# A change to a kernel

A Trainium2 kernel in raw Bass. Each change is traced through the code before it is run; then its result is given, and at the end why.

## The inputs

From the reference program:

~~~python
kernel_name = 'mk_xattn_ffn_d1_seqx_r8_af38a8'
~~~

The reference program's inputs, by name, type and shape:

~~~text
x: float32 [16, 256, 128]
ctx_1024: float32 [16, 1601, 128]
L0_xattn_q_w: float32 [128, 128]
L0_xattn_q_b: float32 [128]
L0_xattn_k_w: float32 [128, 128]
L0_xattn_k_b: float32 [128]
L0_xattn_v_w: float32 [128, 128]
L0_xattn_v_b: float32 [128]
L0_xattn_o_w: float32 [128, 128]
L0_xattn_o_b: float32 [128]
L0_ffn_router_w: float32 [8, 128]
L0_ffn_w1: float32 [8, 128, 512]
L0_ffn_w2: float32 [8, 512, 128]
~~~

## The kernel

This version passes the check below. Parts that the changes do not touch are left out, as marked.

~~~python
from contextlib import ExitStack
import numpy as np
import concourse.bass as bass
from concourse import mybir
F32 = mybir.dt.float32
F32R = mybir.dt.float32r
BF16 = mybir.dt.bfloat16
I32 = mybir.dt.int32
U32 = mybir.dt.uint32
ALU = mybir.AluOpType
ACT = mybir.ActivationFunctionType
AX = mybir.AxisListType.X
P = 128
BATCHES = 16
TOKENS = 256
CONTEXT = 1601
DIM = 128
HEADS = 16
HD = DIM // HEADS
BLOCK = 64
TILES = TOKENS // P
GROUPS = HEADS // 4
UNITS = GROUPS * TILES
EXPERTS = 8
HIDDEN = 512
ALL = BATCHES * TOKENS
CAPACITY = int(1.25 * ALL * 2 / EXPERTS) + 1
QUEUE = 1344
INIT_P = 64
INIT_R = QUEUE // INIT_P
USED = 1284
ROW = DIM + 2
EPS = 1e-5
MASKED = -1e30
FAR = float(1 << 20)
PARTS = 3
PAIRS = 6
FLAG_ROW = PAIRS * HD
MAX_ROWS = FLAG_ROW + 1
CONST_ROWS = P - FLAG_ROW
MASK_ROW = 64
KEY_TILE = [0, 0, 1, 2]
CHUNKS = [512, 512, USED - 1024]
FC = HIDDEN // P
IDENT, COSQ, SINQ, COSK, SINK = 0, P, P + TOKENS, P + 2 * TOKENS, P + 3 * TOKENS
EXPERT = P + 4 * TOKENS
LIMIT = EXPERT + 8
START = LIMIT + 8
TOK = START + 8
CONSTS = TOK + 2
WQ, WQR, WK, WKR, WV, WO, WR = (n * DIM for n in range(7))
WEIGHTS = WR + EXPERTS
def build(nc, x, ctx_in, weights, col_bias, row_bias, consts, consts16, q_rows, k_rows, w1, w2, out):
    scr_q = nc.dram_tensor("q_scratch", [2, MASK_ROW, HEADS * TOKENS], BF16).ap()
    scr_k = nc.dram_tensor("k_scratch", [2, FLAG_ROW, HEADS * TOKENS], BF16).ap()
    scr_m = nc.dram_tensor("maxima_scratch", [2, 2, 2, 16 * P], BF16).ap()
    queues = nc.dram_tensor("queues", [EXPERTS * QUEUE, ROW], F32).ap()
    es = ExitStack()
    with es:
        def sb(name, shape, dt=F32):
            return es.enter_context(nc.sbuf_tensor(name, shape, dt))
        def two(name, shape, dt=F32):
            return [sb(f"{name}{n}", shape, dt) for n in range(2)]
        def sem(name):
            return es.enter_context(nc.semaphore(name))
        bank = [es.enter_context(nc.psum_tensor(f"bank{n}", [P, 512], F32)) for n in range(8)]
        cst = sb("cst", [P, CONSTS])
        cst16 = sb("cst16", [P, 3 * P], BF16)
        wts = sb("wts", [P, WEIGHTS])
        cbias = sb("cbias", [P, 5])
        rbias = sb("rbias", [P, DIM])
        ident = cst[:, IDENT:IDENT + P]
        ident16, earlier16, ones16 = (cst16[:, n * P:(n + 1) * P] for n in range(3))
        count = sb("count", [P, EXPERTS])
        tok = sb("tok", [P, TILES])
        half_neg = sb("half_neg", [P, TILES])
        xin = two("xin", [P, TILES, DIM])
        cin = two("cin", [P, TILES, DIM])
        xn1 = two("xn1", [P, TILES, DIM])
        stats1 = sb("stats1", [P, TILES, 6])
        mv1 = sb("mv1", [P, TILES, 2])
        var1 = sb("var1", [P, TILES])
        rstd1 = sb("rstd1", [P, TILES])
        xcT = two("xcT", [P, 2 * TOKENS])
        straight = sb("straight", [P, 2, TOKENS])
        turned = sb("turned", [P, 2, TOKENS])
        qk = sb("qk", [P, 2, TOKENS])
        rest = sb("rest", [P, 2, TOKENS])
        parts = sb("parts", [P, PARTS, 2, TOKENS], BF16)
        v_sb = two("v_sb", [P, 3, HEADS, 32])
        maxima = two("maxima", [P, HEADS, TILES])
        max_parts = two("max_parts", [P, 2, 8, TILES], BF16)
        maxT = two("maxT", [2 * 8 * TILES, P], BF16)
        probs = two("probs", [P, 512])
        csb = two("csb", [P, GROUPS, TOKENS])
        recip = two("recip", [P, HEADS])
        ctxn = sb("ctxn", [P, TILES, DIM])
        ctxT = sb("ctxT", [P, TOKENS])
        xres = two("xres", [P, TILES, DIM])
        x1 = two("x1", [P, TILES, DIM])
        stats2 = sb("stats2", [P, TILES, 6])
        mv2 = sb("mv2", [P, TILES, 2])
        var2 = sb("var2", [P, TILES])
        rstd2 = sb("rstd2", [P, TILES])
        rows = two("rows", [P, 2, TILES, ROW])
        base = two("base", [P, TILES, DIM])
# ... lines 107 to 111 left out
        top_index = sb("top_index", [P, TILES, 8], U32)
        chosen = sb("chosen", [P, 2, TILES, EXPERTS])
        both16 = sb("both16", [P, TILES, EXPERTS], BF16)
        place = sb("place", [P, TILES, EXPERTS])
        over = sb("over", [P, TILES, EXPERTS])
        place2 = sb("place2", [P, TILES, EXPERTS])
        picked = sb("picked", [P, 2, TILES, EXPERTS])
        index = two("index", [P, 2 * TILES], I32)
        mask_rows = sb("mask_rows", [P, 3, TOKENS], BF16)
        empty = sb("empty", [INIT_P, INIT_R, ROW])
        xs = two("xs", [P, 11, ROW])
        row_gate = two("row_gate", [P, 11])
        row_token = two("row_token", [P, 11], I32)
        w1raw = two("w1raw", [P, HIDDEN])
        w2raw = two("w2raw", [P, FC, DIM])
        w1p = two("w1p", [P, 2, HIDDEN], F32R)
        w2p = two("w2p", [P, 2, FC, DIM], F32R)
        xTp = two("xTp", [P, 2, 512], F32R)
        yT = two("yT", [P, 512])
        ys = two("ys", [P, 4, DIM])
        with ExitStack() as packs:
            def pack_buffers(name, shape):
                return [packs.enter_context(nc.sbuf_tensor(f"{name}{n}", shape, BF16)) for n in range(2)]
            q_pack = pack_buffers("q_pack", [P, HEADS, TOKENS])
            k_pack = pack_buffers("k_pack", [P, 2, HEADS, TOKENS])
        hid = two("hid", [P, FC, 512])
        hidp = two("hidp", [P, 2, FC, 512], F32R)
        S = {}
        for name in """consts_in masks_in pack_rows_in masks_made vbias_mm obias_s x_in c_in init_made init_out dump_out v_ones counted half_set
            stats1_s mv1_s var1_s rstd1_s xn1_s xt_mm xct_s q_mm k_mm roped_q roped_k qk_s part1 rest_s part2 part3
            scr_w packed0 packed1 a_mm max_s mparts mt_mm mt_s mscr_w m_packed0 m_packed1 v_mm v_s b_mm prob_s pv_mm csb_s
            ct_mm rec_s norm_s ctxt_mm ctxt_s y_mm xr_in xrb_s x1_s stats2_s mv2_s var2_s rstd2_s xn2_s
            rowcopy_s base_s tok_s base_out0 base_out1 xn2t_mm xn2t_s logit_mm top_s exp_gate gate_s both_s prefix_mm ranked
            router indexed past_dve past_pool past_sp scattered0 scattered1
            xs_in tags_s w_in w_hi w_lo xt2_mm xt_hi xt_lo up_mm silu_s h_hi h_lo down_mm yt_s yt_mm ys_s added0 added1 added2""".split():
            S[name] = sem(name)
        block = es.enter_context(nc.Block())
        def after(eng, name, per, batch, n=None):
            n = per if n is None else n
            if isinstance(batch, int):
                if batch >= BATCHES:
                    batch, n = BATCHES - 1, per
                if batch * per + n <= 0:
                    return
            eng.wait_ge(S[name], batch * per + n)
        def after_same(eng, name, per, par, pair, ahead):
            n = pair + (par + ahead) // 2
            if not isinstance(n, int) or n >= 0:
                eng.wait_ge(S[f"{name}{(par + ahead) % 2}"], n * per + per)
        CONST_LOADS = 5 * 16
        PACK_ROWS = 6 * 16
        ROUTER = 9
        def apart(eng, name):
            eng.sem_inc(S[name], 1)
        def on(batch):
            return not isinstance(batch, int) or 0 <= batch < BATCHES
        FIRST, LOOP, END, LAST = -4, 2, 10, 18
        def steps(eng, body):
            for k in range(FIRST, LOOP):
                body(k, k % 2, k // 2)
            with eng.Fori(0, (END - LOOP) // 2) as n:
                body(n * 2 + LOOP, 0, n + LOOP // 2)
                body(n * 2 + (LOOP + 1), 1, n + LOOP // 2)
            for k in range(END, LAST):
                body(k, k % 2, k // 2)
        EX_LOOP, EX_END = 1, 7
        def experts(eng, body):
            body(0, 0)
            with eng.Fori(0, (EX_END - EX_LOOP) // 2) as n:
                body(n * 2 + EX_LOOP, 1)
                body(n * 2 + (EX_LOOP + 1), 0)
            body(7, 1)
        NCH = len(CHUNKS)
        def chunk_done(eng, name, per, e, c, n=None):
            n = per if n is None else n
            v = (e * NCH + c) * per + n
            if isinstance(e, int) and v <= 0:
                return
            eng.wait_ge(S[name], v)
        def added_all(eng, e):
            for c in range(NCH):
                eng.wait_ge(S[f"added{c}"], e * (16 * len(tiles_of(c))))
        def tiles_of(c):
            return [(4 * c + t, t * P, min(P, CHUNKS[c] - t * P)) for t in range(-(-CHUNKS[c] // P))]
        @block.sync
        def _(sp):
            def load_x(j, par):
# ... lines 199 to 203 left out
                apart(sp, "past_sp")
                sp.dma_start(xin[par][:], x[j, :, :].rearrange("(t p) c -> p t c", p=P)).then_inc(S["x_in"], 16)
            def load_context(j, par):
                if not on(j):
                    return
                after(sp, "xt_mm", 1, j - 1)
                apart(sp, "past_sp")
                sp.dma_start(cin[par][:], ctx_in[j, 0:TOKENS, :].rearrange("(t p) c -> p t c", p=P)).then_inc(S["c_in"], 16)
            load_x(0, 0)
            load_context(0, 0)
            sp.dma_start(cst[:], consts).then_inc(S["consts_in"], 16)
            sp.dma_start(wts[:], weights).then_inc(S["consts_in"], 16)
            sp.dma_start(cbias[:], col_bias).then_inc(S["consts_in"], 16)
            sp.dma_start(rbias[:], row_bias.unsqueeze(0).to_broadcast([P, DIM])).then_inc(S["consts_in"], 16)
            sp.dma_start(cst16[:], consts16).then_inc(S["consts_in"], 16)
            sp.dma_start(mask_rows[MASK_ROW:P, 0, :], q_rows[MASK_ROW - FLAG_ROW:, :]).then_inc(S["masks_in"], 16)
            sp.dma_start(mask_rows[MASK_ROW:P, 1:3, :], k_rows[MASK_ROW - FLAG_ROW:, :, :]).then_inc(S["masks_in"], 16)
            load_x(1, 1)
            for n in range(2):
                sp.dma_start(scr_q[n, FLAG_ROW:MASK_ROW, :].rearrange("r (h t) -> r h t", h=HEADS),
                             q_rows[0:MASK_ROW - FLAG_ROW, :].unsqueeze(1).to_broadcast(
                                 [MASK_ROW - FLAG_ROW, HEADS, TOKENS])).then_inc(S["pack_rows_in"], 16)
                for v in range(2):
                    sp.dma_start(k_pack[n][FLAG_ROW:MASK_ROW, v, :, :],
                                 k_rows[0:MASK_ROW - FLAG_ROW, v, :].unsqueeze(1).to_broadcast(
                                     [MASK_ROW - FLAG_ROW, HEADS, TOKENS])).then_inc(S["pack_rows_in"], 16)
            def empty_queues(first, last):
                for e in range(first, last):
                    sp.dma_start(queues[e * QUEUE:(e + 1) * QUEUE, :].rearrange("(p r) c -> p r c", p=INIT_P),
                                 empty[:]).then_inc(S["init_out"], 16)
            load_context(1, 1)
            sp.wait_ge(S["init_made"], 2)
            sp.dma_start(out[ALL:ALL + QUEUE, :].rearrange("(p r) c -> p r c", p=INIT_P),
                         empty[:, :, 0:DIM]).then_inc(S["dump_out"], 16)
            empty_queues(0, 2)
            REST_OF_QUEUES = [(2, 4), (4, 6), (6, 7), (7, 8)]
            def parts_out(j, par, s):
                if not on(j):
                    return
                to = (scr_q, scr_k)[s][par, 0:FLAG_ROW, :].rearrange("(n d) (h t) -> (d h) n t", n=PAIRS, h=HEADS)
                if s == 0:
                    for half in range(2):
                        after(sp, f"packed{half}", 32, j - 2)
                        apart(sp, "past_sp")
                    after(sp, "part3", 1, j)
                    apart(sp, "past_sp")
                    for part, at, times in ((0, 0, 3), (1, 3, 2), (2, 5, 1)):
                        sp.dma_start(to[:, at:at + times, :],
                                     parts[:, part, 0, :].unsqueeze(1).to_broadcast([P, times, TOKENS])
                                     ).then_inc(S["scr_w"], 16)
                else:
                    for at, run in ((0, 3), (3, 2), (5, 1)):
                        sp.dma_start(to[:, at:at + run, :], parts[:, 0:run, 1, :]).then_inc(S["scr_w"], 16)
            def pack(j, par, half):
                if not on(j):
# ... lines 259 to 277 left out
            def maxima_in(j, par, half):
# ... lines 279 to 281 left out
                sp.dma_start(q_pack[par][MAX_ROWS:MAX_ROWS + 2, 8 * half:8 * half + 8, :].rearrange("p h t -> p (h t)"),
                             scr_m[par, half]).then_inc(S[f"m_packed{half}"], 16)
            def body(k, par, pair):
                other = 1 - par
                if isinstance(k, int) and k == -2:
                    sp.wait_ge(S["pack_rows_in"], PACK_ROWS)
                pack(k + 1, other, 1)
                maxima_out(k, par, 1)
                parts_out(k + 2, par, 0)
                maxima_in(k, par, 1)
                parts_out(k + 2, par, 1)
                if not (isinstance(k, int) and k == FIRST):
                    if not (isinstance(k, int) and k == FIRST + 1):
                        load_context(k + 4, par)
                    load_x(k + 5, other)
                maxima_out(k + 1, other, 0)
                pack(k + 2, par, 0)
                if on(k - 2):
                    after(sp, "base_s", 1, k - 2)
                    sp.dma_start(out[bass.ds((k - 2) * TOKENS, TOKENS), :].rearrange("(t p) c -> p t c", p=P),
                                 base[par][:]).then_inc(S[f"base_out{par}"], 16)
                maxima_in(k + 1, other, 0)
                if on(k):
                    after(sp, "x1_s", 1, k - 2)
                    apart(sp, "past_sp")
                    after(sp, "xrb_s", 1, k - 1)
                    apart(sp, "past_sp")
                    sp.dma_start(xres[par][:], x[k, :, :].rearrange("(t p) c -> p t c", p=P)).then_inc(S["xr_in"], 16)
                if isinstance(k, int) and -2 <= k < LOOP:
                    empty_queues(*REST_OF_QUEUES[k + 2])
            steps(sp, body)
            def load_expert(e, par):
                if isinstance(e, int) and e >= EXPERTS:
                    return
                if not isinstance(e, int) or e >= 2:
                    sp.wait_ge(S["tags_s"], (e - 1) * 4)
                    apart(sp, "past_sp")
                chunk_done(sp, "xt2_mm", 1, e - 1, 0)
                apart(sp, "past_sp")
                start = e * QUEUE
                sp.dma_start(xs[par][:, 0:10, :],
                             queues[bass.ds(start, 10 * P), :].rearrange("(p t) c -> p t c", t=10)).then_inc(S["xs_in"], 16)
                sp.dma_start(xs[par][0:USED - 10 * P, 10, :],
                             queues[bass.ds(start + 10 * P, USED - 10 * P), :]).then_inc(S["xs_in"], 16)
            def load_weights(e, par):
                if isinstance(e, int) and e >= EXPERTS:
                    return
                if not isinstance(e, int) or e >= 2:
                    sp.wait_ge(S["w_lo"], (e - 1) * 2)
                    apart(sp, "past_sp")
                if not isinstance(e, int) or e >= 1:
                    sp.wait_ge(S["w_hi"], e * 2)
                    apart(sp, "past_sp")
                sp.dma_start(w1raw[par][:], w1[e, :, :]).then_inc(S["w_in"], 16)
                sp.dma_start(w2raw[par][:], w2[e, :, :].rearrange("(c f) h -> f c h", f=P)).then_inc(S["w_in"], 16)
            load_weights(0, 0)
            for n in range(2):
                sp.wait_ge(S[f"scattered{n}"], BATCHES // 2 * 2 * TILES * 16)
            load_expert(0, 0)
            def body2(e, par):
                load_weights(e + 1, 1 - par)
                load_expert(e + 1, 1 - par)
            experts(sp, body2)
            sp.wait_ge(S["init_out"], 16 * EXPERTS)
            sp.wait_ge(S["dump_out"], 16)
            for n in range(2):
                sp.wait_ge(S[f"base_out{n}"], 16 * BATCHES // 2)
            added_all(sp, EXPERTS)
        @block.tensor
        def _(pe):
            def mm(o, l, r, start=True, stop=True):
                return nc.tensor.matmul(o, l, r, start=start, stop=stop)
            ab, bb, cb = bank[0:2], bank[2:4], bank[4]
            m0, m1, m2 = bank[5:8]
            def readers(k, *waits):
                for name, per, batch, n in (waits if isinstance(k, int) else waits[-1:]):
                    after(pe, name, per, batch, n)
            def in_turn(n, this, before):
                return before[n:] + this[:n]
# ... lines 361 to 454 left out
            def context_across(k, par, t):
                j = k - 1
                if on(j):
# ... lines 458 to 462 left out
                    last.then_inc(S["ct_mm"], 1)
            def body(k, par, pair):
                if isinstance(k, int) and k == -1:
                    pe.wait_ge(S["obias_s"], 1)
                for u in range(UNITS):
                    scores_by_key(k, par, u)
                    if u < UNITS - 1:
                        scores_by_query(k + 1, 1 - par, u + 1)
                    else:
                        if isinstance(k, int) and -2 <= k < 0:
                            pe.wait_ge(S["masks_made"], 3 * (k + 3))
                        scores_by_query(k + 2, par, 0)
                    if u == 0:
# ... lines 476 to 499 left out
                    if u == 5:
# ... lines 501 to 506 left out
                        if on(k - 2):
# ... lines 508 to 512 left out
                            mm(m0[:, 16:24], ones16, b[:, 0:8], True, False)
                            mm(m0[:, 16:24], ones16, b[:, 8:16], False, True).then_inc(S["prefix_mm"], 1)
                    if u == 6 and on(k - 1):
                        m2_read(k, 3)
# ... lines 517 to 522 left out
                    else:
                        weigh_values(k, par, u - 1)
            pe.wait_ge(S["consts_in"], CONST_LOADS)
            mm(cb[:, 0:DIM], cbias[:, 4:5].to_broadcast([P, P]), wts[:, WO:WO + DIM]).then_inc(S["vbias_mm"], 1)
            steps(pe, body)
            up, downs, xt, yt = bank[0:4], (bank[4], bank[7]), bank[5], bank[6]
            def rows_across(e, par, c):
                c0 = e * NCH + c
                if c == 0:
                    if isinstance(e, int) and e >= EXPERTS:
                        return
                    pe.wait_ge(S["xs_in"], e * 32 + 32)
                chunk_done(pe, "xt_hi", 1, e, c - 1)
                chunk_done(pe, "xt_lo", 1, e, c - 1)
                for t, col, n in tiles_of(c):
                    last = nc.tensor.transpose(xt[:, col:col + n], xs[par][0:n, t, 0:DIM], ident[0:n, 0:n])
                last.then_inc(S["xt2_mm"], 1)
            def hidden(e, par, c, sp_):
                n = CHUNKS[c]
                chunk_done(pe, "xt_lo", 1, e, c)
                if c == 0:
                    pe.wait_ge(S["w_lo"], 2 * e + 2)
                for f in range(FC):
                    chunk_done(pe, "h_hi", FC, e, c - 1, f + 1)
                    for i, (a, b) in enumerate(((0, 0), (1, 0), (0, 1))):
                        last = mm(up[f][:, 0:n], w1p[par][:, a, f * P:(f + 1) * P], xTp[sp_][:, b, 0:n], i == 0, i == 2)
                    last.then_inc(S["up_mm"], 1)
            def out_of_hidden(e, par, c, sp_):
                n = CHUNKS[c]
                down = downs[sp_]
                chunk_done(pe, "yt_s", 1, e, c - 2)
                for f in range(FC):
                    chunk_done(pe, "h_lo", FC, e, c, f + 1)
                    for i, (a, b) in enumerate(((0, 0), (1, 0), (0, 1))):
                        last = mm(down[:, 0:n], w2p[par][:, a, f, :], hidp[sp_][:, b, f, 0:n],
                                  f == 0 and i == 0, f == FC - 1 and i == 2)
                last.then_inc(S["down_mm"], 1)
            def results_across(e, c, sp_):
                chunk_done(pe, "yt_s", 1, e, c)
                chunk_done(pe, "ys_s", 1, e, c - 1)
                for t, col, n in tiles_of(c):
                    last = nc.tensor.transpose(yt[0:n, (col // P) * DIM:(col // P + 1) * DIM], yT[sp_][:, col:col + n], ident)
                last.then_inc(S["yt_mm"], 1)
            def body2(e, par):
                first = isinstance(e, int) and e == 0
                for c in range(NCH):
                    s = (e_par(par) + c) % 2
                    hidden(e, par, c, s)
                    if c < NCH - 1:
                        rows_across(e, par, c + 1)
                    else:
                        rows_across(e + 1, 1 - par, 0)
                    if c >= 1:
                        out_of_hidden(e, par, c - 1, 1 - s)
                    elif not first:
                        out_of_hidden(e - 1, 1 - par, NCH - 1, 1 - s)
                    if c >= 2:
                        results_across(e, c - 2, s)
                    elif not first:
                        results_across(e - 1, c + 1, s)
            def e_par(par):
                return par * NCH
# ... lines 585 to 613 left out
            def body(k, par, pair):
                copy_maxima(k, 1)
                exponentials(k, par, 0)
                if isinstance(k, int) and k == -1:
                    act.wait_ge(S["v_ones"], 4)
                if on(k + 1):
                    after(act, "v_mm", 1, k + 1)
                    after(act, "pv_mm", UNITS, k - 1)
                    nc.scalar.copy(v_sb[1 - par][:, :, :, 0:HD],
                                   m0[:, 0:3 * P].rearrange("p (a h c) -> p a h c", a=3, c=HD)).then_inc(S["v_s"], 1)
                copy_sums(k - 1, 1 - par, 1)
                exponentials(k, par, 1)
                if on(k + 3):
                    after(act, "xt_mm", 1, k + 3)
                    after(act, "v_mm", 1, k + 1)
                    nc.scalar.copy(xcT[1 - par][:], m1[:]).then_inc(S["xct_s"], 1)
                exponentials(k, par, 2)
                if on(k - 2):
                    after(act, "xn2t_mm", 1, k - 2)
                    after(act, "logit_mm", 1, k - 3)
                    nc.scalar.copy(xn2T[:], m2[:, 0:TOKENS]).then_inc(S["xn2t_s"], 1)
                if on(k - 2):
                    after(act, "xn2_s", 2, k - 2)
                    nc.scalar.copy(rows[par][:, 1, :, 0:DIM], rows[par][:, 0, :, 0:DIM]).then_inc(S["rowcopy_s"], 1)
                exponentials(k, par, 3)
                copy_maxima(k + 1, 0)
                exponentials(k, par, 4)
                copy_sums(k, par, 0)
                if on(k - 2):
                    after(act, "top_s", 1, k - 2)
                    nc.scalar.activation(ediff[:], diff[:], ACT.Exp).then_inc(S["exp_gate"], 1)
                exponentials(k, par, 5)
                if on(k - 1):
                    after(act, "ctxt_mm", 1, k - 1)
                    after(act, "y_mm", 1, k - 2)
                    nc.scalar.copy(ctxT[:], m1[:, 0:TOKENS]).then_inc(S["ctxt_s"], 1)
                exponentials(k, par, 6)
                if on(k + 3):
                    after(act, "qk_s", 1, k + 3)
                    after(act, "scr_w", 96, k + 2)
                    nc.scalar.copy(parts[:, 0, :, :], qk[:]).then_inc(S["part1"], 1)
                exponentials(k, par, 7)
                if on(k + 3):
                    after(act, "rest_s", 1, k + 3)
                    nc.scalar.copy(parts[:, 1, :, :], rest[:]).then_inc(S["part2"], 1)
# ... lines 659 to 679 left out
            def body2(e, par):
                first = isinstance(e, int) and e == 0
                for c in range(NCH):
                    s = (par * NCH + c) % 2
                    for f in range(FC):
                        if f == 2:
                            if c < NCH - 1:
                                split_rows(e, c + 1, 1 - s)
                            else:
                                split_rows(e + 1, 0, 1 - s)
                        chunk_done(act, "up_mm", FC, e, c, f + 1)
                        chunk_done(act, "h_lo", FC, e, c - 2, f + 1)
                        nc.scalar.activation(hid[s][:, f, 0:CHUNKS[c]], up[f][:, 0:CHUNKS[c]], ACT.Silu
                                             ).then_inc(S["silu_s"], 1)
                        if f == 0:
                            chunk_done(act, "down_mm", 1, e, c - 2)
                        nc.scalar.activation(hidp[s][:, 0, f, 0:CHUNKS[c]], up[f][:, 0:CHUNKS[c]], ACT.Silu
                                             ).then_inc(S["h_hi"], 1)
                    if c >= 1:
                        copy_results(e, c - 1, 1 - s)
                    elif not first:
                        copy_results(e - 1, NCH - 1, 1 - s)
                    if c == 0:
                        split_weights(e + 1, 1 - par)
# ... lines 704 to 706 left out
        def _(dve):
# ... lines 708 to 757 left out
            def norm2(k, par, n):
# ... lines 759 to 773 left out
                else:
                    after(dve, "mv2_s", 2, j)
                    after(dve, "rstd2_s", 1, j - 1)
                    v.tensor_scalar(var2[:], mv2[:, :, 1], EPS, None, ALU.add).then_inc(S["var2_s"], 1)
            def normalise_result(k, par, pair, t):
                j = k - 2
                if not on(j):
# ... lines 781 to 785 left out
                v.tensor_scalar(rows[par][:, 0, t, 0:DIM], x1[par][:, t, :], mv2[:, t, 0:1], rstd2[:, t:t + 1],
                                ALU.subtract, ALU.mult).then_inc(S["xn2_s"], 1)
            def context(k):
                j = k - 1
# ... lines 790 to 803 left out
            def rope(k, name, mms, m, which, c0, b0, i):
# ... lines 805 to 809 left out
                v.scalar_tensor_tensor((straight, turned)[i][:, which, :], m[:, i * TOKENS:(i + 1) * TOKENS],
                                       cbias[:, b0 + i:b0 + i + 1], cst[:, c0 + i * TOKENS:c0 + (i + 1) * TOKENS],
                                       ALU.add, ALU.mult).then_inc(S[name], 1)
            def route(k, par, n):
                j = k - 2
                if not on(j):
                    return
                def done(ins):
                    ins.then_inc(S["router"], 1)
                def need(count):
                    after(dve, "router", ROUTER, j, count)
# ... lines 821 to 840 left out
                elif n == 3:
                    need(3)
                    after(dve, "prefix_mm", 1, j - 1)
                    v.tensor_tensor(both16[:], chosen[:, 0, :, :], chosen[:, 1, :, :], ALU.add).then_inc(S["both_s"], 1)
                elif n == 4:
                    after(dve, "prefix_mm", 1, j)
                    dve.wait_ge(S["counted"], 1)
                    after(dve, "ranked", 1, j - 1)
                    done(v.tensor_tensor(place[:], m0[:, 0:16].rearrange("p (t e) -> p t e", t=TILES),
# ... lines 850 to 853 left out
                    done(v.tensor_tensor(over[:], place[:], cst[:, LIMIT:LIMIT + 8].unsqueeze(1).to_broadcast(
                        [P, TILES, EXPERTS]), ALU.is_ge))
                    v.tensor_tensor(count[:], count[:], m0[:, 16:24], ALU.add).then_inc(S["ranked"], 1)
                elif n == 5:
                    need(6)
# ... lines 859 to 861 left out
                elif n == 6:
# ... lines 863 to 866 left out
                    v.tensor_copy(rows[par][:, 0, :, DIM], gate[:, 1, :]).then_inc(S["gate_s"], 1)
                    v.tensor_tensor(rows[par][:, 1, :, DIM], gate[:, 1, :], ediff[:], ALU.mult).then_inc(S["gate_s"], 1)
                else:
                    need(9)
# ... lines 871 to 873 left out
            def masks(n):
                if n == 0:
                    dve.wait_ge(S["masks_in"], 32)
                for dst, src in ((q_pack[n], 0), (k_pack[n][:, 0], 1), (k_pack[n][:, 1], 2)):
                    v.tensor_copy(dst[MASK_ROW:P], mask_rows[MASK_ROW:P, src, :].unsqueeze(1).to_broadcast(
                        [P - MASK_ROW, HEADS, TOKENS])).then_inc(S["masks_made"], 1)
            def start():
                dve.wait_ge(S["vbias_mm"], 1)
                v.tensor_tensor(rbias[:], rbias[:], cb[:, 0:DIM], ALU.add).then_inc(S["obias_s"], 1)
            def body(k, par, pair):
                other = 1 - par
                maximum(k + 1, other, 1)
# ... lines 886 to 931 left out
            def rest_of_rows(e, c, s):
# ... lines 933 to 935 left out
                v.tensor_tensor(xTp[s][:, 1, 0:CHUNKS[c]], xt[:, 0:CHUNKS[c]], xTp[s][:, 0, 0:CHUNKS[c]].bitcast(F32),
                                ALU.subtract).then_inc(S["xt_lo"], 1)
            def rest_of_weights(e, par):
                if isinstance(e, int) and e >= EXPERTS:
                    return
                dve.wait_ge(S["w_hi"], 2 * e + 2)
                v.tensor_tensor(w1p[par][:, 1, :], w1raw[par][:], w1p[par][:, 0, :].bitcast(F32), ALU.subtract
                                ).then_inc(S["w_lo"], 1)
                v.tensor_tensor(w2p[par][:, 1, :, :], w2raw[par][:], w2p[par][:, 0, :, :].bitcast(F32), ALU.subtract
                                ).then_inc(S["w_lo"], 1)
            def weigh_results(e, par, c, s):
                chunk_done(dve, "yt_mm", 1, e, c)
                if isinstance(e, int) or c == 0:
                    dve.wait_ge(S["tags_s"], 4 * e + 4)
                back, since = (c - 2) % NCH, e if c >= 2 else e - 1
                if not isinstance(e, int) or since >= 0:
                    each = 16 * len(tiles_of(back))
                    dve.wait_ge(S[f"added{back}"], since * each + each)
                full = [t for t in tiles_of(c) if t[2] == P]
                part = [t for t in tiles_of(c) if t[2] < P]
                t0, m = full[0][0], len(full)
                ins = v.tensor_tensor(ys[s][:, 0:m, :], yt[:, 0:m * DIM].rearrange("p (t c) -> p t c", c=DIM),
                                      row_gate[par][:, t0:t0 + m].unsqueeze(2).to_broadcast([P, m, DIM]), ALU.mult)
                for t, col, n in part:
                    i = col // P
                    ins = v.tensor_tensor(ys[s][0:n, i, :], yt[0:n, i * DIM:(i + 1) * DIM],
                                          row_gate[par][0:n, t:t + 1].to_broadcast([n, DIM]), ALU.mult)
                ins.then_inc(S["ys_s"], 1)
            rest_of_weights(0, 0)
            rest_of_rows(0, 0, 0)
            def body2(e, par):
                first = isinstance(e, int) and e == 0
                for c in range(NCH):
                    s = (par * NCH + c) % 2
                    for f in range(FC):
                        if f == 2:
                            if c < NCH - 1:
                                rest_of_rows(e, c + 1, 1 - s)
                            else:
                                rest_of_rows(e + 1, 0, 1 - s)
                        chunk_done(dve, "silu_s", FC, e, c, f + 1)
                        chunk_done(dve, "h_hi", FC, e, c, f + 1)
                        v.tensor_tensor(hidp[s][:, 1, f, 0:CHUNKS[c]], hid[s][:, f, 0:CHUNKS[c]],
                                        hidp[s][:, 0, f, 0:CHUNKS[c]].bitcast(F32), ALU.subtract
                                        ).then_inc(S["h_lo"], 1)
                    if c >= 2:
                        weigh_results(e, par, c - 2, s)
                    elif not first:
                        weigh_results(e - 1, 1 - par, c + 1, s)
                    if c == 0:
                        rest_of_weights(e + 1, 1 - par)
            experts(dve, body2)
            e = EXPERTS - 1
            s = (NCH * EXPERTS - 1) % 2
            weigh_results(e, e % 2, NCH - 2, 1 - s)
            weigh_results(e, e % 2, NCH - 1, s)
        @block.gpsimd
        def _(pool):
            g = nc.gpsimd
            g.memset(half_neg[:], -0.5).then_inc(S["half_set"], 1)
            g.memset(empty[:], 0.0).then_inc(S["init_made"], 1)
            pool.wait_ge(S["init_made"], 1)
            g.iota(empty[:, :, DIM + 1].bitcast(I32), pattern=[[1, INIT_R]], base=ALL, channel_multiplier=INIT_R
                   ).then_inc(S["init_made"], 1)
            pool.wait_ge(S["half_set"], 1)
            def rows_out(k, par):
                j = k - 2
                if not on(j):
                    return
                pool.wait_ge(S["init_out"], 16 * EXPERTS)
                after(pool, "gate_s", 3, j)
                after(pool, "rowcopy_s", 1, j)
                after(pool, "tok_s", 2, j)
                apart(pool, "past_pool")
                for n in range(2 * TILES):
                    g.indirect_dma_start(queues, bass.IndirectOffsetOnAxis(ap=index[par][:, n:n + 1], axis=0),
                                         rows[par][:, n // TILES, n % TILES, :], None,
                                         bounds_check=EXPERTS * QUEUE - 1, oob_is_err=False).then_inc(S[f"scattered{par}"], 16)
            def start():
                for n in range(2):
                    g.memset(v_sb[n][:], 0.0).then_inc(S["v_ones"], 1)
                pool.wait_ge(S["v_ones"], 2)
                for n in range(2):
                    g.memset(v_sb[n][:, :, :, HD:2 * HD], 1.0).then_inc(S["v_ones"], 1)
                pool.wait_ge(S["consts_in"], CONST_LOADS)
                g.tensor_copy(count[:], cst[:, START:START + 8]).then_inc(S["counted"], 1)
                g.tensor_copy(tok[:], cst[:, TOK:TOK + 2]).then_inc(S["half_set"], 1)
                pool.wait_ge(S["half_set"], 2)
            def body(k, par, pair):
                if on(k - 2):
                    j = k - 2
                    after(pool, "xn2_s", 2, j)
                    apart(pool, "past_pool")
                    g.tensor_tensor(base[par][:], x1[par][:], rows[par][:, 0, :, 0:DIM], ALU.add).then_inc(S["base_s"], 1)
                    after(pool, "tok_s", 2, j - 1)
                    apart(pool, "past_pool")
                    g.tensor_copy(rows[par][:, :, :, DIM + 1].bitcast(I32),
                                  tok[:].unsqueeze(1).to_broadcast([P, 2, TILES])).then_inc(S["tok_s"], 1)
                    after(pool, "tok_s", 2, j, 1)
                    apart(pool, "past_pool")
                    g.tensor_scalar(tok[:], tok[:], float(TOKENS), None, ALU.add).then_inc(S["tok_s"], 1)
                if on(k + 4):
                    after(pool, "var1_s", 1, k + 4)
                    after(pool, "xn1_s", 2, k + 3)
                    g.tensor_tensor(rstd1[:], var1[:], half_neg[:], ALU.pow).then_inc(S["rstd1_s"], 1)
                if on(k - 1):
                    after(pool, "xr_in", 16, k - 1)
                    pool.wait_ge(S["obias_s"], 1)
                    g.tensor_tensor(xres[1 - par][:], xres[1 - par][:],
                                    rbias[:].unsqueeze(1).to_broadcast([P, TILES, DIM]), ALU.add
                                    ).then_inc(S["xrb_s"], 1)
                if isinstance(k, int) and k == FIRST:
                    start()
                if on(k + 3):
                    after(pool, "roped_q", 2, k + 3)
                    after(pool, "roped_k", 2, k + 3)
                    after(pool, "part1", 1, k + 2)
                    after(pool, "rest_s", 1, k + 2)
                    g.tensor_tensor(qk[:], straight[:], turned[:], ALU.add).then_inc(S["qk_s"], 1)
                    after(pool, "part1", 1, k + 3)
                    after(pool, "part2", 1, k + 2)
                    g.tensor_tensor(rest[:], qk[:], parts[:, 0, :, :], ALU.subtract).then_inc(S["rest_s"], 1)
                if on(k + 3):
                    after(pool, "part2", 1, k + 3)
                    g.tensor_tensor(parts[:, 2, :, :], rest[:], parts[:, 1, :, :], ALU.subtract).then_inc(S["part3"], 1)
                if on(k - 1):
                    after(pool, "var2_s", 1, k - 1)
                    after(pool, "xn2_s", 2, k - 2)
                    g.tensor_tensor(rstd2[:], var2[:], half_neg[:], ALU.pow).then_inc(S["rstd2_s"], 1)
                rows_out(k, par)
            steps(pool, body)
            for n in range(2):
                pool.wait_ge(S[f"base_out{n}"], 16 * BATCHES // 2)
            pool.wait_ge(S["dump_out"], 16)
            def body2(e, par):
                pool.wait_ge(S["xs_in"], e * 32 + 32)
                if not isinstance(e, int) or e > 0:
                    added_all(pool, e - 1)
                apart(pool, "past_pool")
                for n, a, b in ((P, 0, 10), (USED - 10 * P, 10, 11)):
                    g.tensor_copy(row_gate[par][0:n, a:b], xs[par][0:n, a:b, DIM]).then_inc(S["tags_s"], 1)
                    g.tensor_copy(row_token[par][0:n, a:b], xs[par][0:n, a:b, DIM + 1].bitcast(I32)
                                  ).then_inc(S["tags_s"], 1)
                for c in range(NCH):
                    s = (par * NCH + c) % 2
                    chunk_done(pool, "ys_s", 1, e, c)
                    if c == 0:
                        pool.wait_ge(S["tags_s"], 4 * e + 4)
                    if c == 0 and (not isinstance(e, int) or e > 0):
                        added_all(pool, e)
                    apart(pool, "past_pool")
                    for t, col, n in tiles_of(c):
                        g.indirect_dma_start(out, bass.IndirectOffsetOnAxis(
                            ap=row_token[par][0:n, t:t + 1], axis=0),
                            ys[s][0:n, col // P, :], None, compute_op=ALU.add).then_inc(S[f"added{c}"], 16)
            experts(pool, body2)
            added_all(pool, EXPERTS)
def shape_constants():
    f = np.float32
    c = np.zeros((P, CONSTS), f)
    c[:, IDENT:IDENT + P] = np.eye(P, dtype=f)
    half = HD // 2
    freqs = (f(1.0) / f(10000.0) ** (np.arange(half, dtype=f) / f(half))).astype(f)
    ang = np.arange(TOKENS, dtype=f)[None, :] * freqs[(np.arange(P) // HEADS) % half][:, None]
    cos, sin = np.cos(ang).astype(f), np.sin(ang).astype(f)
    sin = np.where((np.arange(P) // HEADS < half)[:, None], -sin, sin)
    scale = f(HD ** -0.5)
    c[:, COSQ:COSQ + TOKENS], c[:, SINQ:SINQ + TOKENS] = cos * scale, sin * scale
    c[:, COSK:COSK + TOKENS], c[:, SINK:SINK + TOKENS] = cos, sin
    e = np.arange(EXPERTS)
    c[:, EXPERT:EXPERT + 8] = e
    c[:, LIMIT:LIMIT + 8] = e * QUEUE + CAPACITY
    c[:, START:START + 8] = e * QUEUE
    c[:, TOK:TOK + 2] = np.arange(P)[:, None] + np.arange(TILES) * P
    c16 = np.zeros((P, 3 * P), f)
    c16[:, 0:P] = np.eye(P)
    c16[:, P:2 * P] = np.triu(np.ones((P, P)), 1)
    c16[:, 2 * P:] = 1
    t = np.arange(TOKENS)
    q = np.zeros((CONST_ROWS, TOKENS), f)
    q[0] = t < BLOCK
    q[MASK_ROW - FLAG_ROW:] = (t % BLOCK)[None, :] == np.arange(BLOCK)[:, None]
    k = np.zeros((CONST_ROWS, 2, TOKENS), f)
    k[0] = np.where(t // BLOCK == 1, MASKED, 0)
    k[1:3] = 1
    j, r = np.arange(BLOCK)[:, None], (t % BLOCK)[None, :]
    for odd in range(2):
        under = (t // BLOCK % 2 == odd)[None, :]
        k[MASK_ROW - FLAG_ROW:, odd] = np.where(np.where(under, r <= j, r >= j), 0, MASKED)
    b = mybir.dt.np(BF16)
    return c, c16.astype(b), q.astype(b), k.astype(b)
def kernel(x, ctx_1024, L0_xattn_q_w, L0_xattn_q_b, L0_xattn_k_w, L0_xattn_k_b, L0_xattn_v_w, L0_xattn_v_b,
# ... lines 1128 to 1149 left out
    ins = [nc.dram_tensor(n, a.shape, mybir.dt.from_np(a.dtype), kind="ExternalInput").ap() for n, a in arrays.items()]
    out = nc.dram_tensor("out", [ALL + QUEUE, DIM], F32, kind="ExternalOutput").ap()
# ... lines 1152 to 1155 left out
~~~

## The check

Each version is built for the chip and then run in the instruction-level simulator with its race detector on. The run must end, and the outputs must be finite and agree with the reference within bounds. A version can fail by a data race, a semaphore race, a deadlock, NaN or inf, wrong values, a read of memory that it has not written, or a refusal by the build. The simulator fills memory that was never written with NaN and refuses most reads of bytes that still belong to an earlier tile.

## Change 1, to the kernel above

~~~diff
--- before.py
+++ after.py
@@ -48,6 +48,10 @@
 START = LIMIT + 8
 TOK = START + 8
 CONSTS = TOK + 2
+PAIR_ROWS = 2 * ALL + QUEUE
+RUN = ALL // P
+SHARES = 8
+SHARE = RUN // SHARES
 WQ, WQR, WK, WKR, WV, WO, WR = (n * DIM for n in range(7))
 WEIGHTS = WR + EXPERTS
 def build(nc, x, ctx_in, weights, col_bias, row_bias, consts, consts16, q_rows, k_rows, w1, w2, out):
@@ -55,6 +59,7 @@
     scr_k = nc.dram_tensor("k_scratch", [2, FLAG_ROW, HEADS * TOKENS], BF16).ap()
     scr_m = nc.dram_tensor("maxima_scratch", [2, 2, 2, 16 * P], BF16).ap()
     queues = nc.dram_tensor("queues", [EXPERTS * QUEUE, ROW], F32).ap()
+    pairs = nc.dram_tensor("pairs", [PAIR_ROWS, DIM], F32).ap()
     es = ExitStack()
     with es:
         def sb(name, shape, dt=F32):
@@ -72,27 +77,15 @@
         ident = cst[:, IDENT:IDENT + P]
         ident16, earlier16, ones16 = (cst16[:, n * P:(n + 1) * P] for n in range(3))
         count = sb("count", [P, EXPERTS])
-        tok = sb("tok", [P, TILES])
+        tok = sb("tok", [P, 2, TILES])
         half_neg = sb("half_neg", [P, TILES])
-        xin = two("xin", [P, TILES, DIM])
-        cin = two("cin", [P, TILES, DIM])
-        xn1 = two("xn1", [P, TILES, DIM])
         stats1 = sb("stats1", [P, TILES, 6])
         mv1 = sb("mv1", [P, TILES, 2])
         var1 = sb("var1", [P, TILES])
         rstd1 = sb("rstd1", [P, TILES])
-        xcT = two("xcT", [P, 2 * TOKENS])
-        straight = sb("straight", [P, 2, TOKENS])
-        turned = sb("turned", [P, 2, TOKENS])
-        qk = sb("qk", [P, 2, TOKENS])
-        rest = sb("rest", [P, 2, TOKENS])
-        parts = sb("parts", [P, PARTS, 2, TOKENS], BF16)
-        v_sb = two("v_sb", [P, 3, HEADS, 32])
         maxima = two("maxima", [P, HEADS, TILES])
         max_parts = two("max_parts", [P, 2, 8, TILES], BF16)
         maxT = two("maxT", [2 * 8 * TILES, P], BF16)
-        probs = two("probs", [P, 512])
-        csb = two("csb", [P, GROUPS, TOKENS])
         recip = two("recip", [P, HEADS])
         ctxn = sb("ctxn", [P, TILES, DIM])
         ctxT = sb("ctxT", [P, TOKENS])
@@ -118,7 +111,6 @@
         picked = sb("picked", [P, 2, TILES, EXPERTS])
         index = two("index", [P, 2 * TILES], I32)
         mask_rows = sb("mask_rows", [P, 3, TOKENS], BF16)
-        empty = sb("empty", [INIT_P, INIT_R, ROW])
         xs = two("xs", [P, 11, ROW])
         row_gate = two("row_gate", [P, 11])
         row_token = two("row_token", [P, 11], I32)
@@ -129,21 +121,40 @@
         xTp = two("xTp", [P, 2, 512], F32R)
         yT = two("yT", [P, 512])
         ys = two("ys", [P, 4, DIM])
-        with ExitStack() as packs:
-            def pack_buffers(name, shape):
-                return [packs.enter_context(nc.sbuf_tensor(f"{name}{n}", shape, BF16)) for n in range(2)]
-            q_pack = pack_buffers("q_pack", [P, HEADS, TOKENS])
-            k_pack = pack_buffers("k_pack", [P, 2, HEADS, TOKENS])
+        with ExitStack() as attention:
+            def early(name, shape, dt=F32):
+                return attention.enter_context(nc.sbuf_tensor(name, shape, dt))
+            def early_two(name, shape, dt=F32):
+                return [early(f"{name}{n}", shape, dt) for n in range(2)]
+            q_pack = early_two("q_pack", [P, HEADS, TOKENS], BF16)
+            k_pack = early_two("k_pack", [P, 2, HEADS, TOKENS], BF16)
+            v_sb = early_two("v_sb", [P, 3, HEADS, 32])
+            csb = early_two("csb", [P, GROUPS, TOKENS])
+            probs = early_two("probs", [P, 512])
+            xcT = early_two("xcT", [P, 2 * TOKENS])
+            straight = early("straight", [P, 2, TOKENS])
+            turned = early("turned", [P, 2, TOKENS])
+            qk = early("qk", [P, 2, TOKENS])
+            rest = early("rest", [P, 2, TOKENS])
+            parts = early("parts", [P, PARTS, 2, TOKENS], BF16)
+            xin = early_two("xin", [P, TILES, DIM])
+            cin = early_two("cin", [P, TILES, DIM])
+            xn1 = early_two("xn1", [P, TILES, DIM])
+            empty = early("empty", [INIT_P, INIT_R, ROW])
+            zeros = early("zeros", [P, 4 * DIM])
         hid = two("hid", [P, FC, 512])
         hidp = two("hidp", [P, 2, FC, 512], F32R)
+        total = sb("total", [P, RUN, DIM])
+        pair = [sb(f"pair{n}", [P, SHARE, 2, DIM]) for n in range(SHARES)]
         S = {}
-        for name in """consts_in masks_in pack_rows_in masks_made vbias_mm obias_s x_in c_in init_made init_out dump_out v_ones counted half_set
+        for name in """consts_in masks_in pack_rows_in masks_made vbias_mm obias_s x_in c_in init_made init_out zeros_made pairs_clear v_ones counted half_set
             stats1_s mv1_s var1_s rstd1_s xn1_s xt_mm xct_s q_mm k_mm roped_q roped_k qk_s part1 rest_s part2 part3
             scr_w packed0 packed1 a_mm max_s mparts mt_mm mt_s mscr_w m_packed0 m_packed1 v_mm v_s b_mm prob_s pv_mm csb_s
             ct_mm rec_s norm_s ctxt_mm ctxt_s y_mm xr_in xrb_s x1_s stats2_s mv2_s var2_s rstd2_s xn2_s
             rowcopy_s base_s tok_s base_out0 base_out1 xn2t_mm xn2t_s logit_mm top_s exp_gate gate_s both_s prefix_mm ranked
             router indexed past_dve past_pool past_sp scattered0 scattered1
-            xs_in tags_s w_in w_hi w_lo xt2_mm xt_hi xt_lo up_mm silu_s h_hi h_lo down_mm yt_s yt_mm ys_s added0 added1 added2""".split():
+            xs_in tags_s w_in w_hi w_lo xt2_mm xt_hi xt_lo up_mm silu_s h_hi h_lo down_mm yt_s yt_mm ys_s added0 added1 added2
+            total_in pair_in first_s total_s out_done""".split():
             S[name] = sem(name)
         block = es.enter_context(nc.Block())
         def after(eng, name, per, batch, n=None):
@@ -233,10 +244,12 @@
                                  empty[:]).then_inc(S["init_out"], 16)
             load_context(1, 1)
             sp.wait_ge(S["init_made"], 2)
-            sp.dma_start(out[ALL:ALL + QUEUE, :].rearrange("(p r) c -> p r c", p=INIT_P),
-                         empty[:, :, 0:DIM]).then_inc(S["dump_out"], 16)
             empty_queues(0, 2)
             REST_OF_QUEUES = [(2, 4), (4, 6), (6, 7), (7, 8)]
+            def clear_pairs(n):
+                sp.dma_start(pairs[0:2 * ALL, :].rearrange("(p n r) c -> p n (r c)", p=P, n=4)[:, n, :]
+                             .rearrange("p (r c) -> p r c", c=4 * DIM),
+                             zeros[:].unsqueeze(1).to_broadcast([P, 4, 4 * DIM])).then_inc(S["pairs_clear"], 16)
             def parts_out(j, par, s):
                 if not on(j):
                     return
@@ -309,6 +322,10 @@
                     sp.dma_start(xres[par][:], x[k, :, :].rearrange("(t p) c -> p t c", p=P)).then_inc(S["xr_in"], 16)
                 if isinstance(k, int) and -2 <= k < LOOP:
                     empty_queues(*REST_OF_QUEUES[k + 2])
+                if isinstance(k, int) and LAST - 4 <= k:
+                    if k == LAST - 4:
+                        sp.wait_ge(S["zeros_made"], 1)
+                    clear_pairs(k - (LAST - 4))
             steps(sp, body)
             def load_expert(e, par):
                 if isinstance(e, int) and e >= EXPERTS:
@@ -341,12 +358,23 @@
             def body2(e, par):
                 load_weights(e + 1, 1 - par)
                 load_expert(e + 1, 1 - par)
+                if isinstance(e, int) and e == 0:
+                    for n in range(2):
+                        sp.wait_ge(S[f"base_out{n}"], 16 * BATCHES // 2)
+                    sp.dma_start(total[:], out[0:ALL, :].rearrange("(p r) c -> p r c", p=P)).then_inc(S["total_in"], 16)
             experts(sp, body2)
             sp.wait_ge(S["init_out"], 16 * EXPERTS)
-            sp.wait_ge(S["dump_out"], 16)
-            for n in range(2):
-                sp.wait_ge(S[f"base_out{n}"], 16 * BATCHES // 2)
+            sp.wait_ge(S["pairs_clear"], 16 * 4)
             added_all(sp, EXPERTS)
+            both = pairs[0:2 * ALL, :].rearrange("(p r w) c -> p r w c", p=P, w=2)
+            for n in range(SHARES):
+                sp.dma_start(pair[n][:], both[:, n * SHARE:(n + 1) * SHARE, :, :]).then_inc(S["pair_in"], 16)
+            sp.wait_ge(S["total_in"], 16)
+            for n in range(SHARES):
+                sp.wait_ge(S["total_s"], n + 1)
+                sp.dma_start(out[0:ALL, :].rearrange("(p r) c -> p r c", p=P)[:, n * SHARE:(n + 1) * SHARE, :],
+                             total[:, n * SHARE:(n + 1) * SHARE, :]).then_inc(S["out_done"], 16)
+            sp.wait_ge(S["out_done"], 16 * SHARES)
         @block.tensor
         def _(pe):
             def mm(o, l, r, start=True, stop=True):
@@ -989,14 +1017,22 @@
             s = (NCH * EXPERTS - 1) % 2
             weigh_results(e, e % 2, NCH - 2, 1 - s)
             weigh_results(e, e % 2, NCH - 1, s)
+            dve.wait_ge(S["total_in"], 16)
+            for n in range(SHARES):
+                here = total[:, n * SHARE:(n + 1) * SHARE, :]
+                dve.wait_ge(S["pair_in"], 16 * n + 16)
+                v.tensor_tensor(here, here, pair[n][:, :, 0, :], ALU.add).then_inc(S["first_s"], 1)
+                dve.wait_ge(S["first_s"], n + 1)
+                v.tensor_tensor(here, here, pair[n][:, :, 1, :], ALU.add).then_inc(S["total_s"], 1)
         @block.gpsimd
         def _(pool):
             g = nc.gpsimd
             g.memset(half_neg[:], -0.5).then_inc(S["half_set"], 1)
             g.memset(empty[:], 0.0).then_inc(S["init_made"], 1)
             pool.wait_ge(S["init_made"], 1)
-            g.iota(empty[:, :, DIM + 1].bitcast(I32), pattern=[[1, INIT_R]], base=ALL, channel_multiplier=INIT_R
+            g.iota(empty[:, :, DIM + 1].bitcast(I32), pattern=[[1, INIT_R]], base=2 * ALL, channel_multiplier=INIT_R
                    ).then_inc(S["init_made"], 1)
+            g.memset(zeros[:], 0.0).then_inc(S["zeros_made"], 1)
             pool.wait_ge(S["half_set"], 1)
             def rows_out(k, par):
                 j = k - 2
@@ -1019,8 +1055,10 @@
                     g.memset(v_sb[n][:, :, :, HD:2 * HD], 1.0).then_inc(S["v_ones"], 1)
                 pool.wait_ge(S["consts_in"], CONST_LOADS)
                 g.tensor_copy(count[:], cst[:, START:START + 8]).then_inc(S["counted"], 1)
-                g.tensor_copy(tok[:], cst[:, TOK:TOK + 2]).then_inc(S["half_set"], 1)
-                pool.wait_ge(S["half_set"], 2)
+                for choice in range(2):
+                    g.tensor_scalar(tok[:, choice, :], cst[:, TOK:TOK + 2], 2.0, float(choice), ALU.mult, ALU.add
+                                    ).then_inc(S["half_set"], 1)
+                pool.wait_ge(S["half_set"], 3)
             def body(k, par, pair):
                 if on(k - 2):
                     j = k - 2
@@ -1030,10 +1068,10 @@
                     after(pool, "tok_s", 2, j - 1)
                     apart(pool, "past_pool")
                     g.tensor_copy(rows[par][:, :, :, DIM + 1].bitcast(I32),
-                                  tok[:].unsqueeze(1).to_broadcast([P, 2, TILES])).then_inc(S["tok_s"], 1)
+                                  tok[:]).then_inc(S["tok_s"], 1)
                     after(pool, "tok_s", 2, j, 1)
                     apart(pool, "past_pool")
-                    g.tensor_scalar(tok[:], tok[:], float(TOKENS), None, ALU.add).then_inc(S["tok_s"], 1)
+                    g.tensor_scalar(tok[:], tok[:], float(2 * TOKENS), None, ALU.add).then_inc(S["tok_s"], 1)
                 if on(k + 4):
                     after(pool, "var1_s", 1, k + 4)
                     after(pool, "xn1_s", 2, k + 3)
@@ -1064,9 +1102,7 @@
                     g.tensor_tensor(rstd2[:], var2[:], half_neg[:], ALU.pow).then_inc(S["rstd2_s"], 1)
                 rows_out(k, par)
             steps(pool, body)
-            for n in range(2):
-                pool.wait_ge(S[f"base_out{n}"], 16 * BATCHES // 2)
-            pool.wait_ge(S["dump_out"], 16)
+            pool.wait_ge(S["pairs_clear"], 16 * 4)
             def body2(e, par):
                 pool.wait_ge(S["xs_in"], e * 32 + 32)
                 if not isinstance(e, int) or e > 0:
@@ -1081,13 +1117,11 @@
                     chunk_done(pool, "ys_s", 1, e, c)
                     if c == 0:
                         pool.wait_ge(S["tags_s"], 4 * e + 4)
-                    if c == 0 and (not isinstance(e, int) or e > 0):
-                        added_all(pool, e)
                     apart(pool, "past_pool")
                     for t, col, n in tiles_of(c):
-                        g.indirect_dma_start(out, bass.IndirectOffsetOnAxis(
-                            ap=row_token[par][0:n, t:t + 1], axis=0),
-                            ys[s][0:n, col // P, :], None, compute_op=ALU.add).then_inc(S[f"added{c}"], 16)
+                        g.indirect_dma_start(pairs, bass.IndirectOffsetOnAxis(
+                            ap=row_token[par][0:n, t:t + 1], axis=0), ys[s][0:n, col // P, :], None,
+                            bounds_check=PAIR_ROWS - 1, oob_is_err=False).then_inc(S[f"added{c}"], 16)
             experts(pool, body2)
             added_all(pool, EXPERTS)
 def shape_constants():
~~~

### Trace

1. The hunks, in order.
 - Constants: PAIR_ROWS = 8192 + 1344 = 9536, RUN = 32, SHARES = 8, SHARE = 4.
 - DRAM `pairs` is added. `tok` becomes [P, 2, TILES].
 - Attention-phase buffers move into a closed `attention` stack with `empty` and a new `zeros`. `hid`, `hidp`, `total` and `pair[0..7]` come after it.
 - Semaphores: `dump_out` goes; `zeros_made`, `pairs_clear`, `total_in`, `pair_in`, `first_s`, `total_s`, `out_done` come.
 - SP: the dump-row write goes. `clear_pairs`, a load of `total`, eight loads of `pair` and eight stores come.
 - DVE: a final loop of two adds per share.
 - Pool: iota base 2*ALL, `zeros` memset, new `tok`, a wait on `pairs_clear`, one `added_all` removed, and a plain scatter into `pairs` in place of an accumulate into `out`.

2. Overlay, in bytes per partition from the stack's start.
 - First layer: q_pack to 16384, k_pack to 49152, v_sb to 61440, csb to 69632, probs to 73728, xcT to 77824, straight/turned/qk/rest to 86016, parts to 89088, xin/cin/xn1 to 95232, empty to 106152, zeros to 108224.
 - Second layer: hid to 16384, hidp to 49152, total to 65536, pair to 98304.
 - So `total` lies over v_sb and csb[0], and `pair` lies over csb[1] through the head of `empty`. `zeros` is untouched.
 - Growth is 2048 bytes. The printed remainder is near 79 KB, which gives about 187 KB against roughly 208 KiB. Space holds.

3. Is `total` loaded while v_sb or csb are still read? SP first waits `base_out0/1` at 128. The store of batch 15 follows `base_s`, which follows `xn2_s`, the result of the attention output. PE's reads of v_sb and csb for batch 15 feed that result. That closes it, with the middle links partly in left-out lines. The `pair` loads come after `added_all(sp, EXPERTS)` and `init_out` at 128, so `empty` is finished as a DMA source.

4. Clearing. `clear_pairs` runs at k = 14..17, n = 0..3. Rows 8192 = 128 x 4 x 16, so a slice is [P, 2048], viewed as [P, 4, 512]. The source is [P, 4, 512] with a zero step, which is legal for a source. `zeros_made` is awaited at k = 14. Pool waits `pairs_clear` at 64, the full total of four DMAs, before any scatter. No byte of rows 0..8191 is left unwritten.

5. Row numbers. `tok` starts at 2*token + choice and grows by 512 per batch of 256 tokens. `rows[par][:, :, :, DIM + 1]` is [P, 2, TILES], the same shape as `tok`. `both` reads row (p*32 + r)*2 + w, which agrees with `out` row p*32 + r. Padding tags run 8192 to 8192 + 63*21 + 20 = 9535, equal to the bound. `half_set` reaches 1 + 2 = 3, as awaited. The values are right.

6. Does removing `added_all(pool, e)` let two experts write one padding row at once? Position i has the same tag in every queue and falls in the same chunk c. `weigh_results` waits `added{back}` with back = (c-2) % 3.
 - (e-1, 2) waits added0 of e-1, before `ys_s` of (e, 0).
 - (e, 0) waits added1 of e-1, before (e, 1).
 - (e, 1) waits added2 of e-1, before (e, 2).
 Pool waits `ys_s` before each scatter, so the same chunk of consecutive experts is ordered. Real pair rows are unique. The same chain keeps each `added{c}` count from mixing experts. Reuse of `row_token[par]` is covered by the `added_all(pool, e - 1)` that stays at the head.

7. Output rows ALL and up are no longer written. How `kernel` slices `out` is left out; the reference has only ALL rows of tokens, and nothing printed reads the rest.

8. The end on SP: `for n in range(SHARES): sp.dma_start(pair[n][:], ...).then_inc(S["pair_in"], 16)`. Eight DMAs go out back to back with no wait between them, all on one semaphore. DVE does `dve.wait_ge(S["pair_in"], 16 * n + 16)` and then reads `pair[n]`. Do increments belong to one DMA each?
 - Each load covers 128 partitions, so each posts sixteen +1s from engines that finish independently.
 - At n = 0 the wait is for 16. Fourteen engines may have finished DMA 0 and two of them also DMA 1: the count is 16 while two engines' partitions of `pair[0]` have not landed.
 - At n = 3 the wait is for 64 out of up to 128, with the same freedom. Only n = 7, waiting for 128, is certain.
 The Trainium skill's DMA page says precisely this: with two DMAs in flight on one semaphore, a wait for 16·(k+1) can pass early, and one semaphore per in-flight slot is needed. It also says that completion is not FIFO per issuing engine.

9. Does another wait close step 8? `total_in` belongs to a different DMA, and `first_s` orders DVE with itself only. SP waits `total_in` after all eight issues, and `total_s` only before stores. Nothing separates the loads. By contrast, older streams are paced: `load_context` waits `xt_mm` of j - 1, the xres load waits `xrb_s` of k - 1, `load_weights` waits `w_hi`, and `base_out` is split by parity. So the printed older streams avoid the pattern and the new loop brings it in.

10. Remaining additions. `first_s` orders the two in-place adds through `here`. `total_s` at n + 1 precedes the store of share n. `out_done` is awaited at its full 128. Operands are fp32 in SBUF, legal for VectorE. The `out` stores follow the `total` load by `total_in`.

11. Weighing. Layout, indices, clearing and scatter ordering hold. The one fault is `pair_in`: partial waits that increments of later DMAs can meet, with `pair[n]` then read too early. The detector should name the wait itself, so a semaphore race is forecast; a data race on `pair[n]` is the other face of the same fault.

Verdict before the run: it fails with a semaphore race (chance of passing: 8 in 100).

### Result

The version failed with a semaphore race.

~~~text
SemaphoreRace: DVE (I-7648) waits for semaphore $203 pair_in >= 16, which can be met by SP (I-822) (incremented it to 16) and also by SP (I-829) (incremented it to 128): on hardware the wait may pass after either.
~~~

## Trying a fix

Step 8 found this fault. The message's DVE wait `pair_in >= 16` is share 0; SP I-822 is the load it means, SP I-829 the eighth, reaching 128. The repair can give each load its own count, as a semaphore per share does while keeping the loads in flight.

~~~diff
--- before.py
+++ after.py
@@ -155,5 +155,5 @@
             router indexed past_dve past_pool past_sp scattered0 scattered1
             xs_in tags_s w_in w_hi w_lo xt2_mm xt_hi xt_lo up_mm silu_s h_hi h_lo down_mm yt_s yt_mm ys_s added0 added1 added2
-            total_in pair_in first_s total_s out_done""".split():
+            total_in pair_in0 pair_in1 pair_in2 pair_in3 pair_in4 pair_in5 pair_in6 pair_in7 first_s total_s out_done""".split():
             S[name] = sem(name)
         block = es.enter_context(nc.Block())
@@ -369,5 +369,5 @@
             both = pairs[0:2 * ALL, :].rearrange("(p r w) c -> p r w c", p=P, w=2)
             for n in range(SHARES):
-                sp.dma_start(pair[n][:], both[:, n * SHARE:(n + 1) * SHARE, :, :]).then_inc(S["pair_in"], 16)
+                sp.dma_start(pair[n][:], both[:, n * SHARE:(n + 1) * SHARE, :, :]).then_inc(S[f"pair_in{n}"], 16)
             sp.wait_ge(S["total_in"], 16)
             for n in range(SHARES):
@@ -1021,5 +1021,5 @@
             for n in range(SHARES):
                 here = total[:, n * SHARE:(n + 1) * SHARE, :]
-                dve.wait_ge(S["pair_in"], 16 * n + 16)
+                dve.wait_ge(S[f"pair_in{n}"], 16)
                 v.tensor_tensor(here, here, pair[n][:, :, 0, :], ALU.add).then_inc(S["first_s"], 1)
                 dve.wait_ge(S["first_s"], n + 1)
~~~

Each `pair_in{n}` receives one DMA's sixteen increments and is awaited at 16, so no other load can meet it. Seven semaphores are added; `pair_in` was $203, and the list's last should then be about $213, under 256. `pairs_clear` and `out_done` are awaited only at their totals. What remains is a fault hidden behind this one: the overlay of `total` and `pair`, or the unwritten tail of `out`, whose use lies in left-out lines. Chance of passing: 86 in 100.

The patched version passed the check.

The pass confirms that a semaphore per share ends the reported race and that the check found no second fault; the patched version was not run on a chip. The patch cures the fault, adds no order among the loads and keeps all eight able to be in flight, at the price of seven more semaphores. The guess of about $213 for the last of them is not shown by the result.

## Why change 1 failed

The rule comes from the Trainium skill's DMA page: a transfer's engines finish independently, so while a later DMA on the same semaphore is in flight, a partial count does not show that the earlier data has landed. Before the change these loads did not exist, since the expert results were accumulated straight into `out`. On a chip the failing version could give wrong sums: DVE could add bytes of `pair[n]` that have not landed; that was not run.

The trace in hindsight. The forecast was right, by the true cause. Step 8 decided it, and step 9 rightly found no other wait between the loads. Recounted: 9536 pair rows, tags up to 9535, `half_set` 3, `pairs_clear` 64, `out_done` 128, overlay ends at 108224 and 98304, growth 2048. The patched version keeps the overlay, the clearing and the scatter order, so the doubts of steps 2 to 6 are settled for the simulator only. Step 3 rested partly on left-out lines, and step 7 on the unseen slicing of `out` in `kernel`.

To carry over. When a change issues several DMAs back to back on one semaphore and a consumer waits for partial counts, check each increment that such a wait does not count. It is safe when it is ordered after the wait, or after the increments that the wait counted. Where it is ordered after neither, as here, give each in-flight load its own semaphore, order the loads, or wait for the full total.
